# A change to a kernel

A Trainium2 kernel in raw Bass. Each change is traced through the code before it is run; then its result is given, and at the end why.

## The inputs

The reference program's inputs, by name, type and shape:

~~~text
x: float32 [100000, 64]
src: int32 [25000]
dst: int32 [25000]
edge_attr_32: float32 [25000, 32]
L0_gnn_W1: float32 [64, 128]
L0_gnn_b1: float32 [128]
L0_gnn_W2: float32 [128, 64]
L0_gnn_b2: float32 [64]
L1_gnn_W1: float32 [5, 64, 128]
L1_gnn_b1: float32 [5, 128]
L1_gnn_W2: float32 [5, 128, 64]
L1_gnn_b2: float32 [5, 64]
L1_gnn_We1: float32 [5, 32, 64]
L1_gnn_be1: float32 [5, 64]
L1_gnn_We2: float32 [5, 64, 64]
L1_gnn_be2: float32 [5, 64]
L1_gnn_res_w: float32 [5]
L1_gnn_dot_scale: float32 [5]
L1_gnn_ln_g: float32 [5, 64]
L1_gnn_ln_b: float32 [5, 64]
~~~

## The kernel

This version passes the check below. Parts that the changes do not touch are left out, as marked.

~~~python
import concourse.bass as bass
from concourse import mybir
from contextlib import ExitStack, contextmanager
fp32 = mybir.dt.float32
i32 = mybir.dt.int32
ALU = mybir.AluOpType
ACT = mybir.ActivationFunctionType
AX = mybir.AxisListType
N = 100000
E = 25000
F = 64
HID = 128
EF = 32
# ... lines 14 to 17 left out
P = 128
ET = 8
BE = ET * P
BODIES = -(-E // BE)
EP = BODIES * BE
GRP = BE // 2
LIVE = -(-(E - (BODIES - 1) * BE) // P)
TILES = EP // P
HT = TILES // 2
PADV = 131071
FAR = 1 << 20
ROWS = BODIES * P * 2 * ET
NB = 8
# ... lines 31 to 37 left out
CREDIT = 4
class Body:
# ... lines 40 to 46 left out
    def at(self, back, skip=0):
        return self.value(("at", back, skip), (self.layer - skip) * self.count + self.i + 1 + CREDIT - back)
    now = property(lambda self: self.at(0))
    prev = property(lambda self: self.at(1))
    older = property(lambda self: self.at(2))
# ... lines 52 to 56 left out
    def in2(self, m=1, more=0, skip=0):
        uses = (self.layer - skip) * ((self.count + 1 - self.u) // 2) + self.j * 2 + self.c // 2 + 1
        return self.value(("in2", m, more, skip), uses * (16 * m) + 16 * more)
    def in4(self, m=1, more=0, skip=0):
        uses = (self.layer - skip) * ((self.count + 3 - self.w) // 4) + self.j + self.c // 4 + 1
        return self.value(("in4", m, more, skip), uses * (16 * m) + 16 * more)
def staged(eng, count, *stages, layer=0):
    top = max(ahead for ahead, _ in stages)
    def beside(c, j, lo, hi):
        bodies = {}
        for ahead, step in stages:
            if lo <= c + ahead < hi:
                if ahead not in bodies:
                    bodies[ahead] = Body(eng, c + ahead, j, count, layer)
                step(bodies[ahead])
    turns = (count - top) // 4
    for c in range(-top, 0):
        beside(c, 0, 0, count)
    with eng.Fori(0, turns) as j:
        for c in range(4):
            beside(c, j, 0, count)
    for c in range(count - 4 * turns):
        beside(c, turns, 0, count - 4 * turns)
def wait_apart(eng, passed, *waits):
    for semaphore, value in waits:
        eng.wait_ge(semaphore, value)
    eng.sem_inc(passed, 1)
# ... lines 84 to 90 left out
def norm_moments(nc, dve, t, s, b, G, np_=P):
# ... lines 92 to 100 left out
def norm_rstd(nc, act, t, s, b, G, epsc, np_=P):
# ... lines 102 to 111 left out
def gnn_kernel(nc, x, src, dst, ea, l0w1, l0b1, l0w2, l0b2, w1, b1, w2, b2, we1, be1, we2, be2,
# ... lines 113 to 115 left out
    agg_d = dram("agg_d", (N + P, F), fp32)
    x1_d = dram("x1_d", (N, F), fp32)
    map_d = dram("map_d", (N, 1), i32)
    src_d = dram("src_d", (EP + 2,), i32)
    dst_d = dram("dst_d", (EP + 2,), i32)
    ea_d = dram("ea_d", (EP, EF), fp32)
    eat_d = dram("eat_d", (BODIES, 2 * EF, GRP), fp32)
    flag_d = dram("flag_d", (EP,), fp32)
    st_d = dram("st_d", (2 * BODIES * P, 2 * ET * F), fp32)
# ... lines 125 to 127 left out
    with ctx:
        def sb(name, shape, dt=fp32):
            return ctx.enter_context(nc.sbuf_tensor(name, shape, dt))
        def pool_sem(name):
            return ctx.enter_context(nc.semaphore(name))
# ... lines 133 to 151 left out
        dsti = sb("dsti", [P, TILES], i32)
        srci = sb("srci", [P, TILES], i32)
        lasti = sb("lasti", [P, TILES], i32)
        srcf = sb("srcf", [P, TILES])
        rowi = sb("rowi", [P, TILES], i32)
        pidx = sb("pidx", [P, 2, TILES], i32)
        flags = sb("flags", [P, BODIES * GRP])
        PS = [ctx.enter_context(nc.psum_tensor(f"bank{i}", [P, 512], fp32)) for i in range(6)]
        PS2 = ctx.enter_context(nc.psum_tensor("banks67", [P, 1024], fp32))
# ... lines 161 to 165 left out
def semaphores(nc, prefix, clear=True):
    mine = []
    with ExitStack() as held:
        def sem(name):
            mine.append(held.enter_context(nc.semaphore(prefix + name)))
            return mine[-1]
        yield sem
        if clear:
            with nc.Block() as block:
                @block.sync
                def _(sp):
                    for k in mine:
# ... lines 178 to 188 stand in the diff
            return ctx.enter_context(nc.sbuf_tensor(name, shape, dt))
        mapfill = sb("mapfill", [CP, N // CP], i32)
        padi = sb("padi", [1, EP - E + 1], i32)
        prec = sb("prec", [1, 1], i32)
        cur = sb("cur", [HT, 2, P], i32)
        prv = sb("prv", [HT, 2, P], i32)
        gt = sb("gt", [HT, 2 * P])
        gtm = sb("gtm", [HT, 1])
        unsorted_i = sb("unsorted_i", [1, 1], i32)
        allkeys = sb("allkeys", [P, EP], i32)
        edgef = sb("edgef", [P, TILES])
# ... lines 200 to 206 left out
        s_ranki = sb("s_ranki", [P, 1], i32)
        s_listi = sb("s_listi", [P, 1], i32)
        s_srci = sb("s_srci", [P, 1], i32)
        s_dsti = sb("s_dsti", [P, 1], i32)
        s_ea = sb("s_ea", [P, EF])
        filled = sem("filled")
        weights_in = sem("weights_in")
        zeroed = sem("zeroed")
        padded = sem("padded")
        copied = sem("copied")
# ... lines 217 to 227 left out
        passed = sem("pool_passed")
        ranked = sem("ranked")
        keys_in, tile_in, moved = (v["pool_sem"](k) for k in ("keys_in", "tile_in", "moved"))
        block = ctx.enter_context(nc.Block())
        @block.sync
        def _(sp):
            sp.dma_start(dst_d[1:E + 1].rearrange("(a b) -> a b", a=8), dst.rearrange("(a b) -> a b", a=8)).then_inc(copied, 16)
            sp.dma_start(src_d[1:E + 1].rearrange("(a b) -> a b", a=8), src.rearrange("(a b) -> a b", a=8)).then_inc(copied, 16)
            sp.dma_start(ea_d[0:E, :].rearrange("(a b) f -> a (b f)", a=100), ea.rearrange("(a b) f -> a (b f)", a=100)).then_inc(copied, 16)
            sp.wait_ge(filled, 1)
            sp.dma_start(dst_d[E + 1:EP + 2].rearrange("(a b) -> a b", a=1), v_pad := padi[0:1, :]).then_inc(padded, 16)
            sp.dma_start(src_d[E + 1:EP + 2].rearrange("(a b) -> a b", a=1), v_pad).then_inc(padded, 16)
            sp.dma_start(dst_d[0:1].rearrange("(a b) -> a b", a=1), prec[:]).then_inc(padded, 16)
            sp.dma_start(src_d[0:1].rearrange("(a b) -> a b", a=1), prec[:]).then_inc(padded, 16)
            sp.wait_ge(filled, 2)
            sp.dma_start(ea_d[E:EP, :].rearrange("(a b) f -> a (b f)", a=100), flags[0:100, 0:(EP - E) // 100 * EF]).then_inc(zeroed, 16)
            sp.wait_ge(copied, 48)
            sp.wait_ge(padded, 64)
# ... lines 246 to 259 stand in the diff
                     (v["b10"][:], v["l0b1"].rearrange("(p o) -> p o", o=1)),
                     (rd[:, 0, :], v["res_w"].rearrange("(o l) -> o l", o=1).to_broadcast([P, L])),
                     (rd[:, 1, :], v["dot_scale"].rearrange("(o l) -> o l", o=1).to_broadcast([P, L]))]
            for h in (0, 1):
# ... lines 264 to 285 left out
        def _(pool):
# ... lines 287 to 300 left out
            with pool.If(unsorted > 0):
                pool.dma_start(allkeys[:], dst_d[1:EP + 1].rearrange("(o e) -> o e", o=1).to_broadcast([P, EP])).then_inc(keys_in, 16)
# ... lines 303 to 306 left out
                def move(lo, n, np_):
# ... lines 308 to 311 left out
                    pool.dma_start(s_ea[0:np_, :], ea[bass.ds(lo, np_), :]).then_inc(tile_in, 16)
                    wait_apart(pool, passed, (tile_in, n * 48), (ranked, n))
                    for to, at, of in ((dst_d.rearrange("(e o) -> e o", o=1), s_listi, s_dsti),
                                       (src_d.rearrange("(e o) -> e o", o=1), s_listi, s_srci), (ea_d, s_ranki, s_ea)):
                        pool.indirect_dma_start(out=to, out_offset=bass.IndirectOffsetOnAxis(ap=at[0:np_, 0:1], axis=0),
                                                in_=of[0:np_, :], in_offset=None).then_inc(moved, 16)
# ... lines 318 to 323 left out
        def _(dve):
# ... lines 325 to 333 left out
            nc.vector.memset(prec[:], -1).then_inc(filled, 1)
            nc.vector.memset(mapfill[:], FAR)
            nc.vector.memset(flags[:], 0.0).then_inc(filled, 1)
# ... lines 337 to 342 left out
            nc.vector.tensor_copy(unsorted_i[:], PS[0][0:1, 0:1]).then_inc(flag_set, 1)
# ... lines 344 to 358 left out
            with dve.If(unsorted > 0):
                dve.wait_ge(keys_in, 16)
                dve.wait_ge(iotas, 1)
                def rank(t, n, np_):
# ... lines 363 to 367 left out
                    with dve.Fori(0, EP // CH) as c:
# ... lines 369 to 375 left out
                        nc.vector.tensor_tensor(s_lt[0:np_, :], s_lt[0:np_, :], s_eq[0:np_, :], ALU.add)
                        nc.vector.tensor_scalar(s_edge[:], s_edge[:], float(CH), None, ALU.subtract)
                        dve.drain()
                        nc.vector.tensor_reduce(s_sum[0:np_, :], s_lt[0:np_, :], AX.X, ALU.add)
                        dve.drain()
                        nc.vector.tensor_tensor(s_rank[0:np_, :], s_rank[0:np_, :], s_sum[0:np_, :], ALU.add)
                        dve.drain()
                    nc.vector.tensor_copy(s_ranki[:], s_rank[:])
                    nc.vector.tensor_scalar(s_listi[:], s_rank[:], 1.0, None, ALU.add).then_inc(ranked, 1)
# ... lines 385 to 389 left out
        def _(pe):
            pe.wait_ge(over, 1)
            pe.wait_ge(base_made, 2)
            nc.tensor.matmul(PS[0][0:1, 0:1], gtm[:, 0:1], v["onesc"][0:HT, 0:1], start=True, stop=True).then_inc(total, 1)
            pe.wait_ge(cen_set, 1)
# ... lines 395 to 404 stand in the diff
        raw = {k: sb(f"raw_{k}", [HT, 2, P], i32) for k in ("src", "cur", "prv", "nxt")}
        rowf = {k: sb(f"rowf_{k}", [HT, 2, P]) for k in ("src", "dst", "last", "eq", "flag")}
        srcbc = sb("srcbc", [P, 2, BE], i32)
        ean = sb("ean", [P, 2, ET, EF])
        eat = sb("eat", [2 * EF, 2, GRP])
        G = sb("fs_G", [P, 2, ET, F])
        H = sb("fs_H", [P, ET, F])
# ... lines 412 to 414 left out
        sc = sb("fs_sc", [P, ET])
        cnt = sb("fs_cnt", [P, ET])
        okm = sb("fs_okm", [P, ET])
        first = sb("fs_first", [P, ET])
# ... lines 419 to 439 stand in the diff
                                 "ea_turned", "eat_set", "copied", "added")
        s = {k: sem(k) for k in body_sems}
        passed, pe_passed = sem("pool_passed"), sem("pe_passed")
        block = ctx.enter_context(nc.Block())
        ea_v = ea_d.rearrange("(b a k p) f -> b a k p f", a=2, k=ET // 2, p=P)
        @block.sync
        def _(sp):
            for k in body_sems:
                sp.sem_inc(s[k], CREDIT)
            for h in (0, 1):
                lo, hi = h * EP // 2, (h + 1) * EP // 2
                for k, of, o in (("src", src_d, 1), ("cur", dst_d, 1), ("prv", dst_d, 0), ("nxt", dst_d, 2)):
                    sp.dma_start(raw[k][:, h, :], of[lo + o:hi + o].rearrange("(q j) -> q j", j=P)).then_inc(raw_in, 16)
            sp.dma_start(eat_d[0], flags[0:2 * EF, 0:GRP]).then_inc(eat_out[0], 16)
# ... lines 454 to 459 stand in the diff
            fv = flag_d.rearrange("(o b a c) -> o a b c", o=1, a=2, c=GRP)
            for a in (0, 1):
                sp.dma_start(flags[a * F:(a + 1) * F, :].rearrange("p (b c) -> p b c", c=GRP),
                             fv[:, a, :, :].to_broadcast([F, BODIES, GRP])).then_inc(flags_in, 16)
            def load(b):
                sp.wait_ge(s["eqs"], b.older)
                sp.dma_start(srcbc[:, b.u, :], src_d[bass.ds(b.i * BE + 1, BE)].rearrange("(o e) -> o e", o=1).to_broadcast([P, BE])).then_inc(src_in[b.u], 16)
                sp.wait_ge(s["ea_turned"], b.older)
                for a in (0, 1):
# ... lines 469 to 511 stand in the diff
            nc.scalar.preload_act_table_set(ACT_SET)
            def front(b):
                act.wait_ge(s["ea_turned"], b.now)
                act.wait_ge(eat_out[b.u], b.in2())
                nc.scalar.copy(eat[:, b.u, :], PS[3][0:2 * EF, 0:GRP]).then_inc(s["eat_set"], 1)
                norm_rstd(nc, act, t, s, b, ET, epsc)
                act.wait_ge(s["eat_set"], b.now)
                act.dma_start(eat_d[bass.ds(b.i, 1)].rearrange("o f c -> (o f) c"), eat[:, b.u, :]).then_inc(eat_out[b.u], 16)
            def back(b):
                act.wait_ge(s["selected"], b.now)
                act.wait_ge(s["added"], b.older)
                nc.scalar.copy(sums[:, b.u].rearrange("p k f -> p (k f)"), PS[4][:]).then_inc(s["summed"], 1)
            staged(act, BODIES, (0, back), (1, front))
            act.wait_ge(eat_out[0], 16 * ((BODIES + 1) // 2 + 1))
            act.wait_ge(eat_out[1], 16 * (BODIES // 2 + 1))
        @block.vector
        def _(dve):
            chain = [0]
            def link(ins):
# ... lines 531 to 537 stand in the diff
            nc.vector.tensor_copy(rowf["dst"][:], raw["cur"][:])
            nc.vector.tensor_tensor(rowf["flag"][:], raw["cur"][:], raw["prv"][:], ALU.is_equal)
            link(nc.vector.tensor_tensor(rowf["eq"][:], raw["cur"][:], raw["nxt"][:], ALU.is_equal))
            link(nc.vector.scalar_tensor_tensor(rowf["last"][:], rowf["eq"][:], float(FAR), rowf["dst"][:], ALU.mult, ALU.add))
            nc.vector.memset(junk[:], 0.0).then_inc(dchain, 1)
            chain[0] += 1
            dve.wait_ge(turned, 1)
            for to, n in ((srci, 0), (srcf, 0), (dsti, 1), (lasti, 2)):
                nb = BODIES
                last = nc.vector.tensor_copy(to[:].rearrange("p (b k a) -> p b a k", b=nb, a=2),
                                             PS[n][:, 0:TILES].rearrange("p (b a k) -> p b a k", b=nb, a=2))
            last.then_inc(lists, 1)
            dve.wait_ge(lists, 1)
            def front(b):
                nc.vector.tensor_copy(sc[:], srcf[:, bass.ds(b.i * ET, ET)]).then_inc(s["sc_set"], 1)
                dve.wait_ge(s["sc_set"], b.now)
                dve.wait_ge(src_in[b.u], b.in2())
                dve.wait_ge(s["selected"], b.prev)
                for k in range(ET):
                    at = (k % 2) * GRP + (k // 2) * P
                    last = nc.vector.tensor_scalar(eq[:, k, :], srcbc[:, b.u, at:at + P], sc[:, k:k + 1], None, ALU.is_equal)
                last.then_inc(s["eqs"], 1)
                dve.wait_ge(s["eqs"], b.now)
                for k in range(ET):
                    last = nc.vector.tensor_tensor_reduce(out=junk[:, k, :], in0=eq[:, k, :], in1=tril[:], scale=1.0, scalar=0.0,
                                                          op0=ALU.mult, op1=ALU.add, accum_out=cnt[:, k:k + 1])
                last.then_inc(s["cnts"], 1)
                nc.vector.tensor_scalar(okm[:], sc[:], float(N), None, ALU.is_lt).then_inc(s["oks"], 1)
                dve.wait_ge(s["cnts"], b.now)
                dve.wait_ge(s["oks"], b.now)
                nc.vector.scalar_tensor_tensor(first[:], cnt[:], 0.5, okm[:], ALU.is_lt, ALU.mult).then_inc(s["firsts"], 1)
                dve.wait_ge(s["firsts"], b.now)
                nc.vector.scalar_tensor_tensor(rel[:], sc[:], spare[:, 0:1], first[:], ALU.subtract, ALU.mult).then_inc(s["rels"], 1)
                dve.wait_ge(s["rels"], b.now)
                dve.wait_ge(s["added"], b.older)
                nc.vector.tensor_scalar(addi[:, b.u, :], rel[:], spare[:, 0:1], None, ALU.add).then_inc(s["addrs"], 1)
                dve.wait_ge(gathered[b.u], b.in2(8))
                norm_stats(nc, dve, t, s, b, G[:, b.u], 0, ET).then_inc(s["stats"], 1)
                norm_moments(nc, dve, t, s, b, ET)
                nc.vector.scalar_tensor_tensor(t["ctr"][:], over(t["tw"][:], F), -0.5, G[:, b.u], ALU.mult, ALU.add).then_inc(s["centred"], 1)
                dve.wait_ge(s["centred"], b.now)
                dve.wait_ge(s["rstd"], b.now)
                nc.vector.scalar_tensor_tensor(H[:], t["ctr"][:], 0.0, over(t["rs"][:], F), ALU.max, ALU.mult).then_inc(s["act_in"], 1)
            staged(dve, BODIES, (1, front))
        @block.tensor
        def _(pe):
            pe.wait_ge(dchain, 2)
            for n, k in enumerate(("src", "dst", "last")):
                for h in (0, 1):
                    last = nc.tensor.transpose(PS[n][:, h * HT:(h + 1) * HT], rowf[k][:, h, :], ident[0:HT, 0:HT])
            last.then_inc(turned, 1)
            def front(b):
                wait_apart(pe, pe_passed, (ea_in[b.u], b.in2(2)), (s["eat_set"], b.prev))
                for k in range(ET // 2):
                    last = nc.tensor.transpose(PS[3][0:2 * EF, k * P:(k + 1) * P],
                                               ean[:, b.u, 2 * k:2 * k + 2, :].rearrange("p a f -> p (a f)"), ident[:])
                last.then_inc(s["ea_turned"], 1)
            def back(b):
                pe.wait_ge(s["act_in"], b.now)
                pe.wait_ge(s["summed"], b.prev)
                for k in range(ET):
                    last = nc.tensor.matmul(PS[4][:, k * F:(k + 1) * F], eq[:, k, :], H[:, k, :], start=True, stop=True)
                last.then_inc(s["selected"], 1)
            staged(pe, BODIES, (0, back), (1, front))
# ... lines 602 to 608 stand in the diff
        def sb(name, shape, dt=fp32):
            return ctx.enter_context(nc.sbuf_tensor(name, shape, dt))
        X = sb("fm_X", [P, 4, NB, F])
        A = sb("fm_A", [P, 4, NB, F])
        H = sb("fm_H", [P, NB, F])
        HA = sb("fm_HA", [P, NB, F])
        HT_ = sb("fm_HT", [P, NB // 2 * P])
# ... lines 616 to 630 stand in the diff
        def rows(b):
            if isinstance(b.i, int) and b.i == FULL:
                return slice(FULL * BN, N), TAIL
            return bass.ds(b.i * BN, BN), P
        def nparts(b):
# ... lines 636 to 643 stand in the diff
                sp.dma_start(X[0:n, b.w], x[r, :].rearrange("(p g) f -> p g f", g=NB)).then_inc(x_in[b.w], 16)
                sp.dma_start(A[0:n, b.w], agg_d[r, :].rearrange("(p g) f -> p g f", g=NB)).then_inc(x_in[b.w], 16)
            def store(b):
                r, n = rows(b)
                sp.wait_ge(s["sum_set"], b.now)
                sp.dma_start(x1_d[r, :].rearrange("(p g) f -> p g f", g=NB), Y[0:n, b.u]).then_inc(y_out[b.u], 16)
            sp.wait_ge(yclear, 1)
            for u in (0, 1):
                sp.dma_start(x1_d[u * BN:(u + 1) * BN, :].rearrange("(p g) f -> p g f", g=NB), Y[:, u]).then_inc(y_out[u], 16)
                sp.wait_ge(y_out[u], 16)
            staged(sp, BLK, (3, load), (0, store))
            sp.wait_ge(y_out[0], 16 * (BLK // 2 + 1))
# ... lines 656 to 662 stand in the diff
                dve.wait_ge(x_in[b.w], b.in4(2))
                norm_stats(nc, dve, t, s, b, X[:, b.w], 0, NB, n).then_inc(s["stats"], 1)
                norm_moments(nc, dve, t, s, b, NB, n)
# ... lines 666 to 708 stand in the diff
            def rstd(b):
                norm_rstd(nc, act, t, s, b, NB, epsc, nparts(b))
            def turned(b):
                n = nparts(b)
                act.wait_ge(s["turned"], b.now)
                act.wait_ge(s["hidden"], b.prev)
                nc.scalar.copy(HT_[:, 0:4 * n], PS[0][:, 0:4 * n]).then_inc(s["turned_set"], 1)
            def back(b):
                n = nparts(b)
                act.wait_ge(s["hidden"], b.now)
                act.wait_ge(s["mlp"], b.prev)
                nc.scalar.activation(R[:, :, 0:4 * n], PS2[:].rearrange("p (a c) -> p a c", a=2)[:, :, 0:4 * n], ACT.Relu,
                                     bias=b10[:, 0:1]).then_inc(s["hidden_set"], 1)
            def out_turned(b):
                n = nparts(b)
                act.wait_ge(s["mlp"], b.now)
                act.wait_ge(s["natural"], b.prev)
                nc.scalar.activation(OT[:, 0:4 * n], PS[2][:, 0:4 * n], ACT.Identity, bias=b20[:, 0:1]).then_inc(s["out_set"], 1)
            staged(act, BLK, (0, back), (1, turned), (2, rstd), (0, out_turned))
        @block.tensor
        def _(pe):
            def turn(b):
                n = nparts(b)
                pe.wait_ge(s["with_sums"], b.now)
                pe.wait_ge(s["turned_set"], b.prev)
# ... lines 734 to 736 left out
                last.then_inc(s["turned"], 1)
            def up(b):
                n = nparts(b)
                pe.wait_ge(s["turned_set"], b.now)
                pe.wait_ge(s["hidden_set"], b.prev)
# ... lines 742 to 745 left out
            def back(b):
                n = nparts(b)
                pe.wait_ge(s["hidden_set"], b.now)
                pe.wait_ge(s["out_set"], b.prev)
# ... lines 750 to 752 left out
            def turn_back(b):
                n = nparts(b)
                pe.wait_ge(s["out_set"], b.now)
                pe.wait_ge(s["sum_set"], b.prev)
# ... lines 757 to 760 left out
def layers(nc, v):
    x1_d, map_d, st_d, st_rows, xd_d, eat_d, out = (v[k] for k in ("x1_d", "map_d", "st_d", "st_rows", "xd_d", "eat_d", "out"))
    ident, cen, avg, ceng, cenb, epsc, gcol, bcol = (v[k] for k in ("ident", "cen", "avg", "ceng", "cenb", "epsc", "gcol", "bcol"))
    wall, wcur, flags, srci, dsti, lasti, pidx = (v[k] for k in ("wall", "wcur", "flags", "srci", "dsti", "lasti", "pidx"))
    PS, PS2 = v["PS"], v["PS2"]
    NORMS = L + 1
    S2 = 2 * ET
    with semaphores(nc, "ly_", clear=False) as sem, ExitStack() as ctx:
        def sb(name, shape, dt=fp32):
            return ctx.enter_context(nc.sbuf_tensor("ly_" + name, shape, dt))
# ... lines 771 to 783 left out
        gi = sb("gi", [P, 4, S2], i32)
# ... lines 785 to 795 left out
        x1_in = [v["pool_sem"](f"x1_in{w}") for w in range(4)]
        xd_out = [sem(f"xd_out{w}") for w in range(4)]
        st_in = [sem(f"st_in{w}") for w in range(4)]
        looked = [v["pool_sem"](f"looked{w}") for w in range(4)]
# ... lines 800 to 802 left out
        scattered = [v["pool_sem"](f"scattered{u}") for u in (0, 1)]
        xn_in = [sem(f"xn_in{w}") for w in range(4)]
        on_out = [sem("on_out0"), sem("on_out1")]
        edge_sems = ("idx", "turned", "xt", "e_up", "e1", "e1_leaky", "hidden", "hb", "hb_leaky", "e_down", "e2", "mlp", "msg", "scan_a",
                     "shift_a", "carb", "scan_b", "shift_b", "car", "back", "sum", "scaled", "gained", "done")
# ... lines 808 to 823 left out
        passed, pe_passed = sem("pool_passed"), sem("pe_passed")
# ... lines 825 to 840 left out
        def _(sp):
# ... lines 842 to 849 left out
            for u in (0, 1):
                sp.dma_start(st_d[u * P:(u + 1) * P, :], NS[:, u].rearrange("p g f -> p (g f)")).then_inc(st_out[u], 16)
# ... lines 852 to 854 left out
            def load_ea(b):
                sp.wait_ge(s["e_up"], b.oldest)
                sp.dma_start(EAT[:, b.w, :], eat_d[bass.ds(b.i, 1)].rearrange("o f c -> (o f) c")).then_inc(ea_in[b.w], 16)
            def load_state(b):
                sp.wait_ge(s["centred"], b.oldest)
                sp.dma_start(ST[:, b.w].rearrange("p g f -> p (g f)"), st_d[before_rows(b), :]).then_inc(st_in[b.w], 16)
# ... lines 861 to 863 left out
            def load_targets(b):
                sp.wait_ge(sl["gone"], b.at(2, L - 1))
                sp.dma_start(XD[:, b.u].rearrange("p g f -> p (g f)"), xd_d[bass.ds(b.i * P, P), :]).then_inc(xd_in[b.u], 16)
            def store_targets(b):
                sp.wait_ge(x1_in[b.w], b.in4(S2))
                sp.dma_start(xd_d[bass.ds(b.i * P, P), :], X1[:, b.w, ET:, :].rearrange("p g f -> p (g f)")).then_inc(xd_out[b.w], 16)
            def store_state(b):
                sp.wait_ge(s["done"], b.now)
                sp.dma_start(st_d[state_rows(b), :], NS[:, b.u].rearrange("p g f -> p (g f)")).then_inc(st_out[b.u], 16)
# ... lines 873 to 875 left out
            def begin(l):
                for u in (0, 1):
                    sp.wait_ge(st_out[u], l * (16 * ((BODIES + 1 - u) // 2)) + 16)
                if isinstance(l, int):
                    for w in range(4):
                        sp.wait_ge(xd_out[w], 16 * ((BODIES + 3 - w) // 4) + 16)
# ... lines 882 to 886 left out
        def _(pool):
            pool.wait_ge(cleared, 1)
            def first_idx(b):
                pool.wait_ge(s0["centred"], b.oldest)
                nc.gpsimd.tensor_copy(gi[:, b.w, 0:ET], srci[:, bass.ds(b.i * ET, ET)])
                nc.gpsimd.tensor_copy(gi[:, b.w, ET:], dsti[:, bass.ds(b.i * ET, ET)]).then_inc(s["idx"], 1)
            def gather_x1(b):
                wait_apart(pool, passed, (s["idx"], b.now), (xd_out[b.w], b.in4()))
                for k in range(S2):
                    pool.indirect_dma_start(out=X1[:, b.w, k, :], out_offset=None, in_=x1_d,
                                            in_offset=bass.IndirectOffsetOnAxis(ap=gi[:, b.w, k:k + 1], axis=0),
                                            bounds_check=N - 1, oob_is_err=False).then_inc(x1_in[b.w], 16)
            def idx(b):
                pool.wait_ge(s["turned"], b.oldest)
                nc.gpsimd.tensor_copy(gi[:, b.w, 0:ET], pidx[:, bass.ds((b.layer + 1) % 2, 1), bass.ds(b.i * ET, ET)].rearrange("p o k -> p (o k)")).then_inc(s["idx"], 1)
            def look(b):
                wait_apart(pool, passed, (s["idx"], b.now), (st_in[b.w], b.in4(skip=1)))
                for k in range(ET):
                    pool.indirect_dma_start(out=ST[:, b.w, k, :], out_offset=None, in_=st_rows,
                                            in_offset=bass.IndirectOffsetOnAxis(ap=gi[:, b.w, k:k + 1], axis=0),
                                            bounds_check=2 * ROWS - 1, oob_is_err=False).then_inc(looked[b.w], 16)
            def last_idx(b):
                nc.gpsimd.tensor_copy(li[:, b.u, :], lasti[:, bass.ds(b.i * ET, ET)]).then_inc(sl["idx"], 1)
            def scatter(b):
                wait_apart(pool, passed, (sl["idx"], b.at(0, L - 1)), (sl["final"], b.at(0, L - 1)))
                for k in range(ET):
# ... lines 913 to 918 stand in the diff
                pool.wait_ge(weights, l + 1)
                if isinstance(l, int):
# ... lines 921 to 927 stand in the diff
                def step(b):
                    pe.wait_ge(*ready(b))
                    pe.wait_ge(s["e2"], b.now)
                    for k in range(ET // 2):
                        last = nc.tensor.transpose(EDGE_IN[:, k * P:(k + 1) * P],
                                                   ST[:, b.w, 2 * k:2 * k + 2, :].rearrange("p a f -> p (a f)"), ident[:])
                    last.then_inc(s["turned"], 1)
                return step
            turn_first = turn(lambda b: (s0["ready"], b.now))
            turn_next = turn(lambda b: (looked[b.w], b.in4(ET, skip=1)))
            def e_up(b):
                pe.wait_ge(ea_in[b.w], b.in4())
                pe.wait_ge(s["xt"], b.prev)
                nc.tensor.matmul(EDGE_IN[:], wcur[0:2 * EF, E1_C:E1_C + HID], EAT[:, b.w, :], start=True, stop=True).then_inc(s["e_up"], 1)
            def up(b):
                pe.wait_ge(s["xt"], b.now)
                pe.wait_ge(s["hb"], b.prev)
                for a in (0, 1):
                    last = nc.tensor.matmul(PS2[:, a * GRP:(a + 1) * GRP], wcur[a * F:(a + 1) * F, W1_C:W1_C + HID],
# ... lines 947 to 951 left out
            def down(b):
                pe.wait_ge(s["hb_leaky"], b.now)
                pe.wait_ge(s["sum"], b.prev)
# ... lines 955 to 963 left out
            def turn_back(b):
# ... lines 965 to 967 left out
                last.then_inc(s["back"], 1)
# ... lines 969 to 975 left out
            def n_c(q):
                def step(b):
                    if q:
                        pe.wait_ge(sn[("normed", q - 1)], b.now)
                        pe.wait_ge(*bank_free(q, b, "normed"))
                    else:
                        pe.wait_ge(sn["first"], b.now)
                    nc.tensor.matmul(CENTRED[PAIR[q]][:, 0:CC], cen[:] if q < 2 else ceng[:, q - 2, :], Y[:, q, :],
                                     start=True, stop=True).then_inc(sn[("centred", q)], 1)
                return step
            def n_v(q):
                def step(b):
                    pe.wait_ge(sn[("squared", q)], b.now)
                    pe.wait_ge(*bank_free(q, b, "log"))
                    if q == CHAIN_STEPS[0][0]:
                        pe.wait_ge(sn["sum"], b.of(AHEAD[NORMS - 1] - AHEAD[q] - 1))
                    nc.tensor.matmul(VAR[PAIR[q]][:, 0:CC], avg[:], SQ[:, PAIR[q], :], start=True, stop=True).then_inc(sn[("var", q)], 1)
# ... lines 993 to 1009 left out
        def _(act):
# ... lines 1011 to 1036 left out
            def n_q(q):
                def step(b):
                    act.wait_ge(sn[("centred", q)], b.now)
                    shift = 0.0 if q < 2 else cenb[:, q - 2:q - 1]
                    nc.scalar.activation(SQ[:, PAIR[q], :], CENTRED[PAIR[q]][:, 0:CC], ACT.Square, bias=shift).then_inc(sn[("squared", q)], 1)
                return step
            def n_r(q):
                def step(b):
                    act.wait_ge(sn[("var", q)], b.now)
                    nc.scalar.activation(LV[:, PAIR[q], :], VAR[PAIR[q]][:, 0:CC], ACT.Ln, bias=epsc[:, 0:1]).then_inc(sn[("log", q)], 1)
                    act.wait_ge(sn[("log", q)], b.now)
                    nc.scalar.activation(RV[:, PAIR[q], :], LV[:, PAIR[q], :], ACT.Exp, scale=-0.5).then_inc(sn[("rstd", q)], 1)
# ... lines 1049 to 1063 left out
        def _(dve):
# ... lines 1065 to 1104 left out
            def stats_sources(ready):
                def step(b):
                    dve.wait_ge(*ready(b))
                    dve.wait_ge(s["var"], b.prev)
                    norm_stats(nc, dve, t1, s, b, ST[:, b.w], 0, ET)
                return step
            def add_sums(b):
                dve.wait_ge(s["back"], b.now)
                nc.vector.tensor_tensor(ST[:, b.w, ET:, :].rearrange("p g f -> p (g f)"), EDGE_OUT[:],
                                        ST[:, b.w, ET:, :].rearrange("p g f -> p (g f)"), ALU.add).then_inc(s["sum"], 1)
            def norm_in(lo, G):
                def step(b):
                    dve.wait_ge(s["sum"], b.now)
                    for g in range(ET):
                        last = nc.vector.bn_stats(t1["st"][:, g + (ET if lo == 0 else 0), :], ST[:, b.w, ET + g, :])
                    last.then_inc(s["stats"], 1)
                    norm_moments(nc, dve, t1, s, b, G)
                return step
            def norm_centre(lo, G):
                def step(b):
                    nc.vector.scalar_tensor_tensor(t1["ctr"][:, 0:G], over(t1["tw"][:, 0:G], F), -0.5, ST[:, b.w, lo:, :],
                                                   ALU.mult, ALU.add).then_inc(s["centred"], 1)
# ... lines 1127 to 1129 left out
            def norm_scale(G):
                def step(b):
                    dve.wait_ge(s["centred"], b.now)
                    dve.wait_ge(s["rstd"], b.now)
                    nc.vector.tensor_tensor(zi[:, 0:G], t1["ctr"][:, 0:G], over(t1["rs"][:, 0:G], F), ALU.mult).then_inc(s["scaled"], 1)
                return step
            def norm_gain(G):
                def step(b):
                    dve.wait_ge(s["scaled"], b.now)
                    nc.vector.tensor_tensor(t1["ctr"][:, 0:G], zi[:, 0:G], row(G_C, G), ALU.mult).then_inc(s["gained"], 1)
# ... lines 1140 to 1150 left out
            def n_y(q):
                def step(b):
                    dve.wait_ge(sn[("rstd", q)], b.now)
                    shift = 0.0 if q < 2 else cenb[:, q - 2:q - 1]
                    nc.vector.scalar_tensor_tensor(Y[:, q + 1, :], CENTRED[PAIR[q]][:, 0:CC], shift, RV[:, PAIR[q], :],
                                                   ALU.add if q else ALU.max, ALU.mult).then_inc(sn[("normed", q)], 1)
# ... lines 1157 to 1168 left out
            ready = lambda b: (s0["ready"], b.now)
            found = lambda b: (looked[b.w], b.in4(ET, skip=1))
# ... lines 1171 to 1200 left out
~~~

## The check

Each version is built for the chip and then run in the instruction-level simulator with its race detector on. The run must end, and the outputs must be finite and agree with the reference within bounds. A version can fail by a data race, a semaphore race, a deadlock, NaN or inf, wrong values, a read of memory that it has not written, or a refusal by the build. The simulator fills memory that was never written with NaN and refuses most reads of bytes that still belong to an earlier tile. The race detector takes semaphore waits and drains, with what follows from them, as order. Queue order serves between TensorE's matmuls and transposes, except in the row-tile case below; on another engine it does not order a compute instruction's write after an earlier compute instruction's read, whatever the distance. It also counts as data races, when nothing orders them, two engines on one PSUM bank and 32-partition quadrant, reads included; two matmuls from different row tiles of one tiling mode into one bank and quadrant; and two Pool instructions in which different Q7 cores both read or both write the same 16 partitions, the cores being counted from each operand's start partition. A wait on an engine's compute instruction covers its earlier compute instructions. Most reads of SBUF or PSUM bytes last written under another tensor's name are refused, padding included.

## Change 1, to the kernel above

~~~diff
--- before.py
+++ after.py
@@ -178,11 +178,10 @@
                         sp.sem_clear(k)
 def setup_edges(nc, v):
     src, dst, ea = v["src"], v["dst"], v["ea"]
-    src_d, dst_d, ea_d, agg_d, map_d, st_d = (v[k] for k in ("src_d", "dst_d", "ea_d", "agg_d", "map_d", "st_d"))
+    src_d, dst_d, ea_d, map_d = (v[k] for k in ("src_d", "dst_d", "ea_d", "map_d"))
     ident, cen, avg, ceng, cenb = (v[k] for k in ("ident", "cen", "avg", "ceng", "cenb"))
     gcol, bcol, wall, wcur, rd, rds = (v[k] for k in ("gcol", "bcol", "wall", "wcur", "rd", "rds"))
     flags, PS, PS2 = v["flags"], v["PS"], v["PS2"]
-    AW = 12516
     CH = 1280
     with semaphores(nc, "") as sem, ExitStack() as ctx:
         def sb(name, shape, dt=fp32):
@@ -246,14 +245,8 @@
             for h in (0, 1):
                 sp.dma_start(cur[:, h, :], dst_d[1 + h * EP // 2:1 + (h + 1) * EP // 2].rearrange("(q j) -> q j", j=P)).then_inc(rows_in, 16)
                 sp.dma_start(prv[:, h, :], dst_d[h * EP // 2:(h + 1) * EP // 2].rearrange("(q j) -> q j", j=P)).then_inc(rows_in, 16)
-            agg_v = agg_d.rearrange("a f -> (a f)").rearrange("(c p b) -> c p b", c=4, p=P)
-            for c in range(4):
-                sp.dma_start(agg_v[c], flags[:, 0:AW]).then_inc(zeroed, 16)
             sp.dma_start(map_d.rearrange("(p b) o -> p (b o)", p=CP), mapfill[:]).then_inc(zeroed, 16)
-            st_v = st_d[BODIES * P:, :].rearrange("(c p) f -> c p f", p=P)
-            for c in range(BODIES):
-                sp.dma_start(st_v[c], flags[:, 0:2 * ET * F]).then_inc(zeroed, 16)
-            sp.wait_ge(zeroed, 96 + 16 * BODIES)
+            sp.wait_ge(zeroed, 32)
         @block.scalar
         def _(act):
             loads = [(v["w10"][0:F, :], v["l0w1"]), (v["w10"][F:P, :], v["l0w1"]), (v["w20"][:], v["l0w2"]),
@@ -395,10 +388,12 @@
             pe.wait_ge(setup_done, 1)
             nc.tensor.matmul(PS[1][:, 0:L], cen[:], bcol[:], start=True, stop=True).then_inc(cenb_mm, 1)
 def first_sums(nc, v):
-    x, agg_d, map_d, src_d, dst_d, ea_d, eat_d, flag_d = (v[k] for k in ("x", "agg_d", "map_d", "src_d", "dst_d", "ea_d", "eat_d", "flag_d"))
+    x, agg_d, st_d, src_d, dst_d, ea_d, eat_d, flag_d = (v[k] for k in ("x", "agg_d", "st_d", "src_d", "dst_d", "ea_d", "eat_d", "flag_d"))
     ident, tril, spare, epsc, flags = (v[k] for k in ("ident", "tril", "spare", "epsc", "flags"))
-    dsti, srci, lasti, srcf, rowi, pidx = (v[k] for k in ("dsti", "srci", "lasti", "srcf", "rowi", "pidx"))
+    dsti, srci, lasti, srcf = (v[k] for k in ("dsti", "srci", "lasti", "srcf"))
     PS = v["PS"]
+    CLEARS = 16
+    AW = (N + P) * F // CLEARS // P
     with semaphores(nc, "fs_") as sem, ExitStack() as ctx:
         def sb(name, shape, dt=fp32):
             return ctx.enter_context(nc.sbuf_tensor(name, shape, dt))
@@ -419,21 +414,22 @@
         rel = sb("fs_rel", [P, ET])
         addi = sb("fs_addi", [P, 2, ET], i32)
         gi = sb("fs_gi", [P, 2, ET], i32)
-        mapi = sb("fs_mapi", [P, 2, ET], i32)
-        mapv = sb("fs_mapv", [P, 2, ET], i32)
+        zeros = sb("fs_zeros", [P, AW])
         t = norm_tiles(sb, ET, "fs")
         raw_in = sem("raw_in")
         cast = sem("cast")
         dchain = sem("dchain")
         turned = sem("turned")
         lists = sem("lists")
+        zeros_set = sem("zeros_set")
+        agg_zeroed = sem("agg_zeroed")
+        st_zeroed = sem("st_zeroed")
         flags_out = sem("flags_out")
         flags_in = sem("flags_in")
         src_in = [sem("src_in0"), sem("src_in1")]
         ea_in = [sem("ea_in0"), sem("ea_in1")]
         eat_out = [sem("eat_out0"), sem("eat_out1")]
         gathered = [v["pool_sem"](f"gathered{u}") for u in (0, 1)]
-        mapped = [v["pool_sem"](f"mapped{u}") for u in (0, 1)]
         one_added = [v["pool_sem"](f"one_added{k}") for k in range(ET)]
         g_clear = sem("g_clear")
         body_sems = NORM_SEMS + ("sc_set", "eqs", "cnts", "oks", "firsts", "rels", "addrs", "act_in", "selected", "summed",
@@ -454,6 +450,10 @@
             sp.wait_ge(eat_out[0], 16)
             sp.dma_start(eat_d[1], flags[0:2 * EF, 0:GRP]).then_inc(eat_out[1], 16)
             sp.wait_ge(eat_out[1], 16)
+            sp.wait_ge(zeros_set, 1)
+            agg_v = agg_d.rearrange("a f -> (a f)").rearrange("(c p b) -> c p b", c=CLEARS, p=P)
+            for c in range(CLEARS):
+                sp.dma_start(agg_v[c], zeros[:]).then_inc(agg_zeroed, 16)
             sp.wait_ge(dchain, 3)
             sp.dma_start(flag_d.rearrange("(h q j) -> q h j", h=2, j=P), rowf["flag"][:]).then_inc(flags_out, 16)
             sp.wait_ge(flags_out, 16)
@@ -469,43 +469,41 @@
                     sp.dma_start(ean[:, b.u].rearrange("p (k a) f -> p a k f", a=2)[:, a],
                                  ea_d[bass.ds(b.i * BE + a * GRP, GRP), :].rearrange("(k p) f -> p k f", p=P)).then_inc(ea_in[b.u], 16)
             staged(sp, BODIES, (1, load))
+            st_v = st_d[BODIES * P:, :].rearrange("(c p) f -> c p f", p=P)
+            for c in range(BODIES):
+                sp.dma_start(st_v[c], zeros[:, 0:2 * ET * F]).then_inc(st_zeroed, 16)
             sp.wait_ge(flags_in, 32)
+            sp.wait_ge(st_zeroed, 16 * BODIES)
         @block.gpsimd
         def _(pool):
             pool.wait_ge(lists, 1)
             pool.wait_ge(g_clear, 1)
             def ready(b):
-                nc.gpsimd.tensor_copy(gi[:, b.u, :], dsti[:, bass.ds(b.i * ET, ET)])
-                nc.gpsimd.tensor_copy(mapi[:, b.u, :], lasti[:, bass.ds(b.i * ET, ET)])
-                nc.gpsimd.tensor_copy(mapv[:, b.u, :], rowi[:, bass.ds(b.i * ET, ET)]).then_inc(s["copied"], 1)
+                nc.gpsimd.tensor_copy(gi[:, b.u, :], dsti[:, bass.ds(b.i * ET, ET)]).then_inc(s["copied"], 1)
                 wait_apart(pool, passed, (s["copied"], b.now), (s["act_in"], b.older))
             def ready_to_add(b):
+                pool.wait_ge(agg_zeroed, 16 * CLEARS)
                 wait_apart(pool, passed, (s["addrs"], b.now), (s["summed"], b.now))
             def add_one(k):
                 def step(b):
                     pool.indirect_dma_start(out=agg_d, out_offset=bass.IndirectOffsetOnAxis(ap=addi[:, b.u, k:k + 1], axis=0),
                                             in_=sums[:, b.u, k, :], in_offset=None, compute_op=ALU.add).then_inc(one_added[k], 16)
-                    pool.indirect_dma_start(out=map_d, out_offset=bass.IndirectOffsetOnAxis(ap=mapi[:, b.u, k:k + 1], axis=0),
-                                            in_=mapv[:, b.u, k:k + 1], in_offset=None,
-                                            bounds_check=N - 1, oob_is_err=False).then_inc(mapped[b.u], 16)
-                return step
-            def gather_two(k):
-                def step(b):
-                    for kk in (2 * k, 2 * k + 1):
-                        pool.indirect_dma_start(out=G[:, b.u, kk, :], out_offset=None, in_=x,
-                                                in_offset=bass.IndirectOffsetOnAxis(ap=gi[:, b.u, kk:kk + 1], axis=0),
-                                                bounds_check=N - 1, oob_is_err=False).then_inc(gathered[b.u], 16)
+                return step
+            def gather_one(k):
+                def step(b):
+                    pool.indirect_dma_start(out=G[:, b.u, k, :], out_offset=None, in_=x,
+                                            in_offset=bass.IndirectOffsetOnAxis(ap=gi[:, b.u, k:k + 1], axis=0),
+                                            bounds_check=N - 1, oob_is_err=False).then_inc(gathered[b.u], 16)
                 return step
             def landed(k):
                 def step(b):
                     wait_apart(pool, passed, (one_added[k], b.value("adds", (b.i + 1) * 16)))
                 return step
             def all_added(b):
-                pool.wait_ge(mapped[b.u], b.in2(8))
                 pool.sem_inc(s["added"], 1)
-            steps = [(1, ready), (0, ready_to_add)]
+            steps = [(2, ready), (0, ready_to_add)]
             for k in range(ET):
-                steps += [(0, add_one(k))] + [(1, gather_two(k))] * (k < ET // 2) + [(0, landed(k))]
+                steps += [(0, add_one(k)), (2, gather_one(k)), (0, landed(k))]
             staged(pool, BODIES, *steps, (0, all_added))
         @block.scalar
         def _(act):
@@ -531,7 +529,7 @@
                 chain[0] += 1
                 ins.then_inc(dchain, 1)
                 dve.wait_ge(dchain, chain[0])
-            nc.vector.memset(pidx[:], FAR)
+            nc.vector.memset(zeros[:], 0.0).then_inc(zeros_set, 1)
             nc.vector.memset(G[:], 0.0).then_inc(g_clear, 1)
             dve.wait_ge(raw_in, 128)
             nc.vector.tensor_copy(rowf["src"][:], raw["src"][:])
@@ -602,7 +600,7 @@
 def first_mlp(nc, v):
     x, agg_d, map_d, x1_d = (v[k] for k in ("x", "agg_d", "map_d", "x1_d"))
     ident, epsc, w10, w20, b10, b20 = (v[k] for k in ("ident", "epsc", "w10", "w20", "b10", "b20"))
-    srci, pidx, PS, PS2 = v["srci"], v["pidx"], v["PS"], v["PS2"]
+    srci, lasti, rowi, pidx, PS, PS2 = (v[k] for k in ("srci", "lasti", "rowi", "pidx", "PS", "PS2"))
     BN = P * NB
     BLK = FULL + 1
     with semaphores(nc, "fm_") as sem, ExitStack() as ctx:
@@ -616,15 +614,17 @@
         OT = sb("fm_OT", [P, 512])
         R = sb("fm_R", [P, 2, 512])
         Y = sb("fm_Y", [P, 2, NB, F])
-        pi = sb("fm_pi", [P, 2, 2], i32)
-        pv = sb("fm_pv", [P, 2, 2], i32)
+        pi = sb("fm_pi", [P, 2, ET], i32)
+        pv = sb("fm_pv", [P, 2, ET], i32)
         t = norm_tiles(sb, NB, "fm")
         x_in = [sem(f"x_in{w}") for w in range(4)]
         y_out = [sem("y_out0"), sem("y_out1")]
+        mapped = [v["pool_sem"](f"mapped{u}") for u in (0, 1)]
         looked = [v["pool_sem"](f"fm_looked{u}") for u in (0, 1)]
         body_sems = NORM_SEMS + ("act_in", "with_sums", "turned", "turned_set", "hidden", "hidden_set", "mlp", "out_set", "natural", "sum_set")
         s = {k: sem(k) for k in body_sems}
-        looking = sem("looking")
+        map_sems = ("map_idx", "map_sent", "look_idx", "looked_set")
+        s |= {k: sem(k) for k in map_sems}
         passed = sem("pool_passed")
         yclear = sem("yclear")
         block = ctx.enter_context(nc.Block())
@@ -636,8 +636,8 @@
             return TAIL if isinstance(b.i, int) and b.i == FULL else P
         @block.sync
         def _(sp):
-            for k in body_sems:
-                sp.sem_inc(s[k], CREDIT)
+            for k in s.values():
+                sp.sem_inc(k, CREDIT)
             def load(b):
                 r, n = rows(b)
                 sp.wait_ge(s["sum_set"], b.oldest)
@@ -656,7 +656,6 @@
             sp.wait_ge(y_out[1], 16 * (BLK // 2 + 1))
         @block.vector
         def _(dve):
-            nc.vector.memset(pv[:], FAR)
             nc.vector.memset(Y[:], 0.0).then_inc(yclear, 1)
             def front(b):
                 n = nparts(b)
@@ -666,43 +665,47 @@
                 nc.vector.scalar_tensor_tensor(t["ctr"][0:n], over(t["tw"][0:n], F), -0.5, X[0:n, b.w], ALU.mult, ALU.add).then_inc(s["centred"], 1)
                 dve.wait_ge(s["centred"], b.now)
                 dve.wait_ge(s["rstd"], b.now)
-                dve.wait_ge(s["with_sums"], b.prev)
                 nc.vector.scalar_tensor_tensor(H[0:n], t["ctr"][0:n], 0.0, over(t["rs"][0:n], F), ALU.max, ALU.mult).then_inc(s["act_in"], 1)
+            def add_sums(b):
+                n = nparts(b)
+                dve.wait_ge(s["act_in"], b.now)
+                dve.wait_ge(s["turned"], b.prev)
+                nc.vector.tensor_tensor(HA[0:n], H[0:n], A[0:n, b.w], ALU.add).then_inc(s["with_sums"], 1)
             def back(b):
                 n = nparts(b)
                 dve.wait_ge(s["natural"], b.now)
                 dve.wait_ge(y_out[b.u], b.in2())
                 nc.vector.tensor_tensor(Y[0:n, b.u].rearrange("p g f -> p (g f)"), PS[3][0:n, :],
                                         X[0:n, b.w].rearrange("p g f -> p (g f)"), ALU.add).then_inc(s["sum_set"], 1)
-            staged(dve, BLK, (2, front), (0, back))
+            staged(dve, BLK, (2, front), (0, back), (2, add_sums))
         @block.gpsimd
         def _(pool):
-            pool.wait_ge(yclear, 1)
-            def front(b):
-                n = nparts(b)
-                pool.wait_ge(s["act_in"], b.now)
-                pool.wait_ge(s["turned"], b.prev)
-                nc.gpsimd.tensor_tensor(HA[0:n], H[0:n], A[0:n, b.w], ALU.add).then_inc(s["with_sums"], 1)
-            def look(tiles, slot, n):
-                nc.gpsimd.tensor_copy(pi[:, slot, :], srci[:, tiles]).then_inc(looking, 1)
-                nc.gpsimd.memset(pv[:, slot, :], FAR).then_inc(looking, 1)
-                wait_apart(pool, passed, (looking, n * 3 - 1))
-                for k in (0, 1):
-                    pool.indirect_dma_start(out=pv[:, slot, k:k + 1], out_offset=None, in_=map_d,
-                                            in_offset=bass.IndirectOffsetOnAxis(ap=pi[:, slot, k:k + 1], axis=0),
-                                            bounds_check=N - 1, oob_is_err=False).then_inc(looked[slot], 16)
-            def found(tiles, slot, n, uses):
-                pool.wait_ge(looked[slot], uses)
-                nc.gpsimd.tensor_copy(pidx[:, 0, tiles], pv[:, slot, :]).then_inc(looking, 1)
-                pool.wait_ge(looking, n * 3)
-            def look_b(b):
-                look(bass.ds(b.i * 2, 2), b.u, b.i + 1)
-            def found_b(b):
-                found(bass.ds(b.i * 2, 2), b.u, b.i + 1, b.in2(2))
-            staged(pool, BLK, (0, look_b), (2, front), (0, found_b))
-            for i in range(BLK, TILES // 2):
-                look(slice(2 * i, 2 * i + 2), i % 2, i + 1)
-                found(slice(2 * i, 2 * i + 2), i % 2, i + 1, 32 * (i // 2 + 1))
+            def fill_map(b):
+                pool.wait_ge(s["map_sent"], b.older)
+                nc.gpsimd.tensor_copy(pi[:, b.u, :], lasti[:, bass.ds(b.i * ET, ET)])
+                nc.gpsimd.tensor_copy(pv[:, b.u, :], rowi[:, bass.ds(b.i * ET, ET)]).then_inc(s["map_idx"], 1)
+                wait_apart(pool, passed, (s["map_idx"], b.now))
+                for k in range(ET):
+                    pool.indirect_dma_start(out=map_d, out_offset=bass.IndirectOffsetOnAxis(ap=pi[:, b.u, k:k + 1], axis=0),
+                                            in_=pv[:, b.u, k:k + 1], in_offset=None,
+                                            bounds_check=N - 1, oob_is_err=False).then_inc(mapped[b.u], 16)
+            def filled(b):
+                pool.wait_ge(mapped[b.u], b.in2(ET))
+                pool.sem_inc(s["map_sent"], 1)
+            def look(b):
+                pool.wait_ge(s["looked_set"], b.older)
+                nc.gpsimd.tensor_copy(pi[:, b.u, :], srci[:, bass.ds(b.i * ET, ET)])
+                nc.gpsimd.memset(pv[:, b.u, :], FAR).then_inc(s["look_idx"], 1)
+                wait_apart(pool, passed, (s["look_idx"], b.now))
+                for k in range(ET):
+                    pool.indirect_dma_start(out=pv[:, b.u, k:k + 1], out_offset=None, in_=map_d,
+                                            in_offset=bass.IndirectOffsetOnAxis(ap=pi[:, b.u, k:k + 1], axis=0),
+                                            bounds_check=N - 1, oob_is_err=False).then_inc(looked[b.u], 16)
+            def found(b):
+                pool.wait_ge(looked[b.u], b.in2(ET))
+                nc.gpsimd.tensor_copy(pidx[:, 0, bass.ds(b.i * ET, ET)], pv[:, b.u, :]).then_inc(s["looked_set"], 1)
+            staged(pool, BODIES, (1, fill_map), (0, filled))
+            staged(pool, BODIES, (1, look), (0, found))
         @block.scalar
         def _(act):
             nc.scalar.preload_act_table_set(ACT_SET)
@@ -913,6 +916,7 @@
                     pool.indirect_dma_start(out=out, out_offset=bass.IndirectOffsetOnAxis(ap=li[:, b.u, k:k + 1], axis=0),
                                             in_=XD[:, b.u, k, :], in_offset=None,
                                             bounds_check=N - 1, oob_is_err=False).then_inc(scattered[b.u], 16)
+            def scattered_all(b):
                 pool.wait_ge(scattered[b.u], b.in2(ET, skip=L - 1))
                 pool.sem_inc(sl["gone"], 1)
             def begin(l):
@@ -921,7 +925,7 @@
                     for u in (0, 1):
                         pool.wait_ge(on_out[u], 16 * (L - 1) * ((BODIES + 1 - u) // 2) + 16)
             all_layers(pool, begin, [(3, first_idx), (3, gather_x1)], [(3, idx), (3, look)],
-                       [(3, idx), (3, look), (0, last_idx), (0, scatter)])
+                       [(0, last_idx), (0, scatter), (3, idx), (3, look), (0, scattered_all)])
         @block.tensor
         def _(pe):
             def turn(ready):
~~~

### Trace

1. Hunks in order.
 - setup_edges: drops the `agg_d` and `st_d` clears. `zeroed` target goes from `96 + 16 * BODIES` to 32.
 - first_sums names: `CLEARS = 16`, a new `AW`, new tile `zeros`, new `zeros_set`, `agg_zeroed`, `st_zeroed`. `mapi`, `mapv`, `mapped` go.
 - first_sums SP: 16 clears of `agg_d`, then BODIES clears of `st_d`.
 - first_sums Pool: `ready` and the gathers move from ahead 1 to ahead 2; map scatters go; `ready_to_add` waits on `agg_zeroed`.
 - first_sums DVE: memset of `zeros` replaces the memset of `pidx`.
 - first_mlp: `pi`, `pv` become `[P, 2, ET]`; new `mapped` and four `map_sems`; `add_sums` moves from Pool to DVE; Pool fills the map, then looks it up.
 - layers: the scatter's completion wait moves to `scattered_all`, and `last_idx`, `scatter` come before `idx`, `look`.

2. Sizes. BODIES = ceil(25000/1024) = 25, EP = 25600, TILES = 200. AW = 100128*64/16/128 = 3129, and 3129*16*128 = 6408192 = 100128*64, so the clear is exact. `zeros[:, 0:1024]` fits. `st_d` holds 50*128 rows, and rows from 3200 make 25 chunks of 128.

3. Setup count. `zeroed` now has the `ea_d` pad and the `map_d` fill: 2*16 = 32. The value matches.

4. Could an add into `agg_d` run before its clear? `pool.wait_ge(agg_zeroed, 16 * CLEARS)` asks for 256, the full total of 16 DMAs, and the clears follow `sp.wait_ge(zeros_set, 1)`. That order holds. The `st_d` clears are joined by `sp.wait_ge(st_zeroed, 16 * BODIES)`.

5. first_sums Pool loop bounds. top = 2, turns = (25-2)//4 = 5. The prologue is c = -2, -1; the loop reaches body 21 at most; the tail covers c = 0..4, bodies 20..24. All bodies run once per stage.

6. `G` two ahead. At turn c, `gather_one` writes `G[:, b.u]` for body c+2, the slot of body c. `ready` waits `s["act_in"], b.older`, which is `act_in` of body c, and DVE raises it after `centred` of c, the last reader of `G`. `gathered[b.u]` for c+2 also rises only after DVE passed its in2(8) for c, so that wait meets no foreign increments.

7. `gi` two ahead. The write is `nc.gpsimd.tensor_copy(gi[:, b.u, :], ...)`, and it stands before the `act_in` wait in `ready`. Does anything finish the gathers that read the slot?
 - Turn -2: copy `gi[0]` for body 0, then eight gathers with indices `gi[:, 0, k]`.
 - Turn -1: copy `gi[1]` for body 1; `act_in` asked is 1+1+4-2 = 4, the credit; eight gathers.
 - Turn 0: the first instruction is the copy for body 2 into `gi[0]`. Pool has so far waited only on `lists`, `g_clear`, `copied` and `act_in` at credit values. Nothing has waited for `gathered[0]`.
 So the copy at turn 0 overwrites indices of body 0's gathers with no wait on their completion.

8. A middle trip, c = 8. The copy for body 10 writes `gi[0]`, read by body 8's gathers issued in turn 6. Turn 7 waited `act_in` of 7, `addrs` and `summed` of 7, and the `one_added` values of body 7. `act_in` of 8 is awaited only after the copy. Before the change, the copy at turn c for body c+1 followed `summed` of c-1, hence `act_in` and `gathered` of c-1; the move to ahead 2 lost that chain.

9. Can the `landed` waits of turn 7 stand in? They wait for add DMAs issued after body 8's gathers. The Trainium skill's DMA page says that nothing orders DMAs across the 16 engines and that completion of a DMA's own semaphore is the order available, so an add landing says nothing about an earlier gather. If the index read were charged to the Pool instruction that makes the descriptors, a wait on a later DMA might be taken to cover it. But at turn 0 even that is missing: the prologue turns have no `add_one` and no `landed` (body -1 does not exist), and Pool queue order does not order a write after an earlier read. One wait could cover it: turn -1 waits `copied` of body 1, raised by a Pool tensor_copy issued after body 0's gathers. If the read is charged to Pool's own stream, that wait covers it; if it belongs to the gather DMA, it does not. Under the DMA reading the pair is unordered on every schedule.

10. first_mlp Pool. `fill_map` waits `map_sent` of b-2, raised after `mapped[b.u]` reached in2(8), so both `pi` and `pv` slots are free there. Body 0 asks 3 against credit 4; body 2 asks 5, one real completion. `look` uses `looked_set` the same way. The second staged call starts after `filled` of bodies 23 and 24, so no scatter into `map_d` overlaps a lookup. `rowi` and `lasti` are persistent tiles; the `rowi` writer is in left-out lines.

11. `pidx`. Slot 0 is written for all 25*8 = 200 columns by `found`. Slot 1 lost its FAR memset; its real writer is not printed, and layers needs row values there, so nothing is concluded.

12. DVE `add_sums`. It reads `H` for body c+2; the next turn's `front` overwrites `H`. The removed wait was `with_sums` prev. `dve.wait_ge(s["centred"], b.now)` waits on a later DVE instruction than the add and so covers its read. `HA` is guarded by `turned` prev, and `A[:, b.w]` by `sum_set` oldest.

13. Does DVE lock up? In turn c, `front(c+2)` needs `rstd(c+2)`, which ACT raises after its `turned(c+1)`, so `turned` prev is already met. `with_sums(c+2)` now also follows `natural(c)`; a cycle would need PE to turn c+2 before turning back c. The PE list is left out, while ACT takes `turned` at ahead 1. No cycle is shown.

14. layers Pool. `scatter(c)` waits `final(c)` before `look(c+3)`. The ahead values of the readers of `looked` are left out. The `li` slot of c-2 was finished by `scattered_all` two turns earlier, before `last_idx` rewrites it.

15. Weighing. Clears, counts, map fill and `add_sums` hold on the printed lines. The layers and PE orders cannot be decided. The fault met first is in first_sums: the `gi` copy at turn 0 overwrites the index slot of body 0's gathers before any wait on `gathered` or on the matching `act_in`. Doubt remains over whether the index read is charged to the DMA or to Pool's issue. The forecast is a data race on `gi`.

Verdict before the run: it fails with a data race (chance of passing: 38 in 100).

### Result

The version failed with a data race.

~~~text
RaceCondition: Single-core race (core 0)
WRITE(fs_gi) without proper synchronization with prior op READ(fs_gi) that updates gathered0 to 16, but this WRITE only waited on gathered0 >= 0.
Prior Instruction I-669 :  PL DMACopy out=[dt.float32@fs_G_set:[[1024, 128], [1, 64]]] in=[dt.float32@in_x_dram_set:[[64, 100000], [1, 64]], dt.int32@fs_gi_set:[[16, 128], [1, 1]], R[Pool_val_99999_667]] queue=qPoolDynamic mode=Copy oob_is_err=False cce_op=AluOpType.bypass single_packet=False ant_dge_precooked=False  update:S[gathered0]+=16
[cut]
~~~

## Trying a fix

Steps 7 and 8 found it: the cut message's READ of `fs_gi` is a body 0 gather raising `gathered0` to 16, and `gathered0 >= 0` means the refill waited for none. The `act_in` wait must precede the copy; it also frees `G`.

~~~diff
--- before.py
+++ after.py
@@ -480,6 +480,7 @@
             pool.wait_ge(g_clear, 1)
             def ready(b):
+                pool.wait_ge(s["act_in"], b.older)
                 nc.gpsimd.tensor_copy(gi[:, b.u, :], dsti[:, bass.ds(b.i * ET, ET)]).then_inc(s["copied"], 1)
-                wait_apart(pool, passed, (s["copied"], b.now), (s["act_in"], b.older))
+                wait_apart(pool, passed, (s["copied"], b.now))
             def ready_to_add(b):
                 pool.wait_ge(agg_zeroed, 16 * CLEARS)
~~~

For body 2 the wait asks 5, the credit of 4 plus body 0. DVE raises that `act_in` only after `gathered[0]` reached 128, so all eight index reads are over before the copy. The same wait already stood before the gathers, so it adds no new dependency between engines and no space. The remaining risk is a fault this one hid: the new Pool order in `layers` against left-out stages, or slot 1 of `pidx` without its memset. Chance of passing: 77 in 100.

The patched version passed the check.

The run confirms that the check accepts the patched version; it was not run on a chip. The patch cures the fault: every refill of a `gi` slot now follows the full gather count of the body that used it. It gives up only the overlap of that small copy with the `act_in` wait, since the gathers stood behind it already. The try says that the `act_in` wait must precede the copy, which is stricter than the rule: a wait for the full `gathered` count of the body that last used the slot, placed before the copy, would order the pair as well. The new `layers` order and `pidx` without its memset passed along, but no run tested either alone.

## Why change 1 failed

The deciding rule comes from the message: the read of an index list lasts until the gather's own semaphore. Before the change the lead was one body, and turn c-1 had waited for `summed` of c-1, which follows that body's `act_in` and full `gathered` wait, before the slot was rewritten. Whether a chip suffers is unclear: Q7 cores build the descriptors, and the `copied` wait for body 1 lies between.

The trace in hindsight. The forecast was right, and steps 7 and 8 decided it. Step 9 left open whether the index read belongs to Pool's own stream or to the gather DMA; the message settles that the checker charges it to the gather. Step 9 also goes too far in saying that an add's landing says nothing about an earlier gather: within one ring a later packet's write comes after an earlier packet's read. The patched version keeps the map, `add_sums` and layers changes, so the doubts of steps 11, 13 and 14, which rested on left-out lines, produced no failure in the simulator.

To carry over. When a stage is moved further ahead over double-buffered slots, check the wait before every write into a slot, the offset list of an indirect DMA included; a wait that guards the gather's destination but follows the index copy does not protect the indices.
